# Graph-layer kernel: filling of the constant rows and masks, and the semaphore counts that publish them

A Trainium2 kernel in raw Bass, reviewed for correctness before it was run.

## The reference

~~~python
import numpy as np
import jax
import jax.numpy as jnp
def _softmax(x, axis=-1):
    return jax.nn.softmax(x, axis=axis)
def _gelu(x):
    return jax.nn.gelu(x, approximate=True)
def _silu(x):
    return jax.nn.silu(x)
def _sigmoid(x):
    return jax.nn.sigmoid(x)
def _layernorm(x, axis=-1, eps=1e-05):
    m = jnp.mean(x, axis=axis, keepdims=True)
    v = jnp.var(x, axis=axis, keepdims=True)
    return (x - m) / jnp.sqrt(v + eps)
def _scatter_add(tgt, idx, src, axis=0):
    return tgt.at[idx].add(src)
def _segment_sum(src, seg, n):
    return jax.ops.segment_sum(src, seg, n)
kernel_name = 'mk_gnn_resnorm_d1_gnn_r8_3713f8'
def setup_inputs(seed: int=0):
    np.random.seed(seed)
    _w = jnp.asarray
    def _rec_inputs():
        import jax
        import jax.numpy as jnp
        _gk = jax.random.key(seed)
        x = -0.000202 + 1 * jax.random.normal(jax.random.fold_in(_gk, 1), (6250, 128), jnp.float32)
        src = jax.random.randint(jax.random.fold_in(_gk, 2), (200000,), 0, 6250, jnp.int32)
        dst = jnp.minimum((6250 * jax.random.uniform(jax.random.fold_in(_gk, 3), (200000,)) ** 2.0).astype(jnp.int32), 49999)
        _o = jnp.argsort(dst, stable=True)
        src = src[_o]
        dst = dst[_o]
        edge_attr_64 = -7.08334e-05 + 0.999895 * jax.random.normal(jax.random.fold_in(_gk, 11), (200000, 64), jnp.float32)
        return (x, src, dst, edge_attr_64)
    x, src, dst, edge_attr_64 = _rec_inputs()
    def _L0_gnn_setup():
        import jax, jax.numpy as jnp
        import numpy as np
        N = 6250
        E = 75000
        HID = 128
        EDIM = 64
        BN_EPS = 1e-05
        key = jax.random.key(seed)
        ks = jax.random.split(key, 10)
        s = 1.0 / np.sqrt(HID)
        se = 1.0 / np.sqrt(EDIM)
        return {'x': jax.random.normal(ks[0], (N, HID), jnp.float32), 'edge_attr': jax.random.normal(ks[1], (E, EDIM), jnp.float32), 'We': jax.random.uniform(ks[2], (EDIM, HID), jnp.float32, -se, se), 'be': jnp.zeros((HID,), jnp.float32), 'W1': jax.random.uniform(ks[3], (HID, HID), jnp.float32, -s, s), 'b1': jnp.zeros((HID,), jnp.float32), 'W2': jax.random.uniform(ks[4], (HID, HID), jnp.float32, -s, s), 'b2': jnp.zeros((HID,), jnp.float32), 'gamma': jnp.ones((HID,), jnp.float32), 'beta': jnp.zeros((HID,), jnp.float32), 'eps': jnp.zeros((), jnp.float32), 'edge_index': jax.random.randint(ks[5], (2, E), 0, N, jnp.int32)}
    _L0_gnn_all = _L0_gnn_setup()
    _L0_gnn_in = {k: v for k, v in _L0_gnn_all.items() if k in ('We', 'be', 'W1', 'b1', 'W2', 'b2', 'gamma', 'beta', 'eps')}
    del _L0_gnn_all
    return {'x': x, 'src': src, 'dst': dst, 'edge_attr_64': edge_attr_64, 'L0_gnn_We': _L0_gnn_in['We'], 'L0_gnn_be': _L0_gnn_in['be'], 'L0_gnn_W1': _L0_gnn_in['W1'], 'L0_gnn_b1': _L0_gnn_in['b1'], 'L0_gnn_W2': _L0_gnn_in['W2'], 'L0_gnn_b2': _L0_gnn_in['b2'], 'L0_gnn_gamma': _L0_gnn_in['gamma'], 'L0_gnn_beta': _L0_gnn_in['beta'], 'L0_gnn_eps': _L0_gnn_in['eps']}
def reference(x, src, dst, edge_attr_64, L0_gnn_We, L0_gnn_be, L0_gnn_W1, L0_gnn_b1, L0_gnn_W2, L0_gnn_b2, L0_gnn_gamma, L0_gnn_beta, L0_gnn_eps):
    import jax
    import jax.numpy as jnp
    def _L0_gnn_ref(x, edge_attr, We, be, W1, b1, W2, b2, gamma, beta, eps, edge_index):
        import jax, jax.numpy as jnp
        import numpy as np
        N = 6250
        E = 75000
        HID = 128
        EDIM = 64
        BN_EPS = 1e-05
        src, dst = (edge_index[0], edge_index[1])
        msg = jax.nn.relu(x[src] + edge_attr @ We + be)
        aggr = jax.ops.segment_sum(msg, dst, num_segments=N)
        h = (1.0 + eps) * x + aggr
        h = jax.nn.relu(h @ W1 + b1) @ W2 + b2
        mu = jnp.mean(h, axis=0)
        var = jnp.var(h, axis=0)
        h = (h - mu) * jax.lax.rsqrt(var + BN_EPS) * gamma + beta
        return jax.nn.relu(h) + x
    edge_index = jnp.stack([src, dst])
    x = _layernorm(x + _L0_gnn_ref(x, edge_attr_64, L0_gnn_We, L0_gnn_be, L0_gnn_W1, L0_gnn_b1, L0_gnn_W2, L0_gnn_b2, L0_gnn_gamma, L0_gnn_beta, L0_gnn_eps, edge_index), axis=-1)
    return x
_drawn_inputs = setup_inputs
def setup_inputs(seed=0):
    import zlib
    import numpy as np
    out = dict(_drawn_inputs(seed))
    spreads = {'L0_gnn_be': (0.0, 0.1),
     'L0_gnn_b1': (0.0, 2.0),
     'L0_gnn_b2': (0.0, 2.0),
     'L0_gnn_gamma': (1.0, 0.2),
     'L0_gnn_beta': (0.0, 0.1)}
    factors = {}
    for name, (base, spread) in spreads.items():
        noise = np.random.default_rng([zlib.crc32(name.encode()), seed]).standard_normal(out[name].shape)
        drawn = base * np.exp(spread * noise) if base else spread * noise
        out[name] = jnp.asarray(drawn.astype(out[name].dtype))
    for name, factor in factors.items():
        out[name] = (out[name] * factor).astype(out[name].dtype)
    return out
~~~

## The kernel before

This version failed with a data race:

~~~text
RaceCondition: Serialization hazard (Pool instruction with Q7 core 4 writing SBUF partitions 64-79 then Pool instruction with Q7 core 0 writing SBUF partitions 64-79): the earlier instruction is Pool instruction #7 and engine Pool is only synchronized with Pool instructions through #4 when the current instruction issues; two Q7 cores both reading, or both writing, the same 16 SBUF partitions at the same time can corrupt data and hang the Pool engine (seen on trn2 hardware). Make the Pool engine wait for the earlier instruction's completion before it issues the current one.
Earlier instruction:
I-162 :  PL Iota out=[dt.int32@iota_i_set:[[64, 128], [1, 64]]] pattern=[[1, 64]] base=0 channel_multiplier=0  update:S[s_const]++1
Current instruction:
I-163 :  PL Memset out=[dt.float32@ea0_set+98304:[[1536, 1], [1, 1536]]] mode=Const constant=1065353216  update:S[s_const]++1
~~~

~~~python
import concourse.bass as bass
from concourse import mybir
from contextlib import ExitStack
def gine_layer_kernel(
    nc: bass.Bass,
    x: bass.AP,
    xt: bass.AP,
    src_loop: bass.AP,
    src_col: bass.AP,
    dst_tiles: bass.AP,
    dst_last: bass.AP,
    eat: bass.AP,
    we: bass.AP,
    be: bass.AP,
    w1: bass.AP,
    b1: bass.AP,
    w2: bass.AP,
    b2: bass.AP,
    gamma: bass.AP,
    beta: bass.AP,
    eps: bass.AP,
    out: bass.AP,
):
    fp32 = mybir.dt.float32
    i32 = mybir.dt.int32
    ALU = mybir.AluOpType
    ACT = mybir.ActivationFunctionType
    AX = mybir.AxisListType
    P = 128
    N, HID = x.shape
    EDIM, E = eat.shape
    K = EDIM + 1
    BN_EPS = LN_EPS = 1e-5
    GROUP = 4
    WIN = 64
    SLOTS = 6
    HALF = GROUP * SLOTS // 2
    ITERS = src_loop.shape[0] // 2
    FULL = E // P
    REST = E - FULL * P
    GE = GROUP * P
    LOOPED = ITERS * SLOTS
    LASTT = FULL - LOOPED * GROUP
    GROUPS = LOOPED + 1
    LASTG = LOOPED
    assert 0 <= LASTT < GROUP and REST > 0
    NBLK = -(-N // P)
    GBLK = -(-GROUPS // P)
    CH = 500
    CHUNKS = [(c, min(CH, N - c)) for c in range(0, N, CH)]
    BATCHES = [(0, 13), (13, 12), (25, 12), (37, 12)]
    assert BATCHES[-1][0] + BATCHES[-1][1] == NBLK
    BANK = 512
    WALL = -(-N // BANK)
    SPLIT = [(0, 7), (7, WALL)]
    ctx = ExitStack()
    with ctx:
        def sb(name, shape, dt=fp32):
            return ctx.enter_context(nc.sbuf_tensor(name, shape, dt))
        def sem(name):
            return ctx.enter_context(nc.semaphore(name))
        accT = sb("accT", [HID, N + WIN])
        xT = sb("xT", [HID, N])
        ea = [sb(f"ea{h}", [K, HALF * P]) for h in range(2)]
        xg = sb("xg", [P, SLOTS, GROUP, HID])
        pre = sb("pre", [P, 2, GROUP, HID])
        msg = sb("msg", [P, 2, GROUP, HID])
        hot = sb("hot", [P, 2, GROUP, WIN])
        idxb = [sb(f"idxb{h}", [P, HALF], i32) for h in range(2)]
        idx_last = sb("idx_last", [P, GROUP], i32)
        dsti = sb("dsti", [P, FULL + 1], i32)
        rel = sb("rel", [P, FULL + 1])
        least = sb("least", [P, GROUPS])
        leastT = sb("leastT", [P, GBLK])
        diag = sb("diag", [P, GBLK, P])
        base = sb("base", [P, GROUPS])
        basei = sb("basei", [P, GROUPS], i32)
        over = sb("over", [P, 2])
        overT = sb("overT", [1, 1])
        flag = sb("flag", [1, 1], i32)
        iota_i = sb("iota_i", [P, WIN], i32)
        iota = sb("iota", [P, WIN])
        ident = sb("ident", [P, P])
        ones = sb("ones", [P, P])
        wea = sb("wea", [K, HID])
        w1s = sb("w1s", [HID, HID])
        w2s = sb("w2s", [HID, HID])
        par = sb("par", [HID, 5])
        b1s, b2s, gms, bts, eps1 = (par[:, j:j + 1] for j in range(5))
        h1 = sb("h1", [HID, 2, BANK])
        bnst = sb("bnst", [HID, len(CHUNKS), 6])
        bn = sb("bn", [HID, 8])
        lnst = sb("lnst", [P, NBLK, 6])
        ln = sb("ln", [P, 6, NBLK])
        y = sb("y", [P, 2, 13, HID])
        hot_all = sb("hot_all", [P, N])
        iota_all = sb("iota_all", [P, N])
        g_idx = sb("g_idx", [P, 1], i32)
        g_ea = sb("g_ea", [K, P])
        g_xg = sb("g_xg", [P, HID])
        g_msg = sb("g_msg", [P, HID])
        g_dst = sb("g_dst", [P, 4])
        ps = ctx.enter_context(nc.psum_tensor("ps", [P, 8, BANK], fp32))
        def ps_lin(k):
            return ps[:, k, :].rearrange("p (t n) -> p t n", t=GROUP)
        def ps_win(k):
            return ps[:, 2 + k, 0:WIN]
        s_const = sem("s_const")
        s_apart = sem("s_apart")
        s_small = sem("s_small")
        s_dst = sem("s_dst")
        s_xt = sem("s_xt")
        s_ea = [sem("s_ea0"), sem("s_ea1")]
        s_idx = [sem("s_idx0"), sem("s_idx1")]
        s_xg = [sem(f"s_xg{g}") for g in range(SLOTS)]
        s_last = sem("s_last")
        s_pro = sem("s_pro")
        s_tr = sem("s_tr")
        s_init = sem("s_init")
        s_lin = sem("s_lin")
        s_pre = sem("s_pre")
        s_msg = sem("s_msg")
        s_hot = sem("s_hot")
        s_win = sem("s_win")
        s_acc = sem("s_acc")
        s_flag = sem("s_flag")
        g_const = sem("g_const")
        g_load = sem("g_load")
        g_gat = sem("g_gat")
        g_lin = sem("g_lin")
        g_vec = sem("g_vec")
        g_sum = sem("g_sum")
        s_agg = sem("s_agg")
        s_m1 = sem("s_m1")
        s_h1 = sem("s_h1")
        s_m2 = sem("s_m2")
        s_h2 = sem("s_h2")
        s_st = sem("s_st")
        s_bn = sem("s_bn")
        s_sd = sem("s_sd")
        s_relu = sem("s_relu")
        s_z = sem("s_z")
        s_zt = sem("s_zt")
        s_ln = sem("s_ln")
        s_lsd = sem("s_lsd")
        s_y = sem("s_y")
        s_out = sem("s_out")
        block = ctx.enter_context(nc.Block())
        def wait_apart(eng, semaphore, value):
            eng.wait_ge(semaphore, value)
            eng.sem_inc(s_apart, 1)
        LAST = [(j, P) for j in range(LASTT)] + [(LASTT, REST)]
        LAST_E0 = LASTG * GE
        @block.sync
        def _(sp):
            def load_half(i, h):
                sp.dma_start(idxb[h][:, :], src_loop[2 * i + h]).then_inc(s_idx[h], 16)
                sp.dma_start(ea[h][0:EDIM, :], eat[:, bass.ds((2 * i + h) * (HALF * P), HALF * P)])\
                  .then_inc(s_ea[h], 16)
            load_half(0, 0)
            sp.dma_start(dsti[:, 0:FULL], dst_tiles).then_inc(s_dst, 16)
            sp.dma_start(dsti[0:REST, FULL:FULL + 1], dst_last).then_inc(s_dst, 16)
            load_half(0, 1)
            for j, r in LAST:
                e0 = LAST_E0 + j * P
                sp.dma_start(idx_last[0:r, j:j + 1], src_col[e0:e0 + r, :]).then_inc(s_last, 16)
            with sp.Fori(1, ITERS) as i:
                for h in range(2):
                    for g in range(h * SLOTS // 2, (h + 1) * SLOTS // 2):
                        wait_apart(sp, s_xg[g], i * (16 * GROUP))
                    wait_apart(sp, s_lin, (i - 1) * SLOTS + (h + 1) * (SLOTS // 2))
                    load_half(i, h)
            sp.wait_ge(s_lin, (ITERS - 1) * SLOTS + SLOTS // 2)
            sp.dma_start(ea[0][0:EDIM, 0:E - LAST_E0], eat[:, LAST_E0:E]).then_inc(s_ea[0], 16)
            sp.wait_ge(s_flag, 1)
            many = sp.value_load(flag[0:1, 0:1], min_val=0, max_val=1)
            with sp.If(many > 0):
                def tile(t, r, n):
                    wait_apart(sp, g_sum, n * len(SPLIT))
                    sp.dma_start(g_idx[0:r, :], src_col[bass.ds(t * P, r), :]).then_inc(g_load, 16)
                    sp.dma_start(g_ea[0:EDIM, 0:r], eat[:, bass.ds(t * P, r)]).then_inc(g_load, 16)
                sp.dma_start(g_idx[0:P, :], src_col[0:P, :]).then_inc(g_load, 16)
                sp.dma_start(g_ea[0:EDIM, 0:P], eat[:, 0:P]).then_inc(g_load, 16)
                with sp.Fori(1, FULL) as t:
                    tile(t, P, t)
                tile(FULL, REST, FULL)
            for n, (b0, nb) in enumerate(BATCHES):
                sp.wait_ge(s_y, n + 1)
                whole = nb if (b0 + nb) * P <= N else nb - 1
                sp.dma_start(out[b0 * P:(b0 + whole) * P, :].rearrange("(b p) h -> p b h", p=P),
                             y[:, n % 2, 0:whole, :]).then_inc(s_out, 16)
                if whole < nb:
                    rows = N - (b0 + whole) * P
                    sp.dma_start(out[(b0 + whole) * P:N, :], y[0:rows, n % 2, whole, :]).then_inc(s_out, 16)
            sp.wait_ge(s_out, 16 * (len(BATCHES) + (N % P > 0)))
        @block.gpsimd
        def _(pool):
            pool.memset(ident[:, :], 0.0).then_inc(s_const, 1)
            pool.iota(iota_i[:, :], pattern=[[1, WIN]], base=0, channel_multiplier=0).then_inc(s_const, 1)
            for h in range(2):
                pool.memset(ea[h][EDIM:K, :], 1.0).then_inc(s_const, 1)
            pool.wait_ge(s_const, 4)
            pool.affine_select(out=ident[:, :], in_=ident[:, :], compare_op=ALU.not_equal, fill=1.0,
                               base=0, pattern=[[-1, P]], channel_multiplier=1).then_inc(s_const, 1)
            def gather(slot, j, rows, index, done):
                pool.indirect_dma_start(
                    out=xg[0:rows, slot, j, :], out_offset=None, in_=x,
                    in_offset=bass.IndirectOffsetOnAxis(ap=index, axis=0)).then_inc(done, 16)
            def iteration(i, first):
                for g in range(SLOTS):
                    h, at = divmod(g * GROUP, HALF)
                    if at == 0:
                        wait_apart(pool, s_idx[h], (i + 1) * 16)
                    if not first:
                        wait_apart(pool, s_pre, (i - 1) * SLOTS + g + 1)
                    for j in range(GROUP):
                        gather(g, j, P, idxb[h][:, at + j:at + j + 1], s_xg[g])
            iteration(0, True)
            with pool.Fori(1, ITERS) as i:
                iteration(i, False)
            pool.wait_ge(s_last, 16 * len(LAST))
            pool.wait_ge(s_pre, (ITERS - 1) * SLOTS + 1)
            for j, r in LAST:
                gather(0, j, r, idx_last[0:r, j:j + 1], s_xg[0])
            pool.wait_ge(s_flag, 1)
            many = pool.value_load(flag[0:1, 0:1], min_val=0, max_val=1)
            with pool.If(many > 0):
                pool.iota(iota_all[:, :].bitcast(i32), pattern=[[1, N]], base=0, channel_multiplier=0)\
                    .then_inc(g_const, 1)
                pool.memset(g_ea[EDIM:K, :], 1.0).then_inc(g_const, 1)
                def tile(r, n):
                    wait_apart(pool, g_load, (n + 1) * 32)
                    pool.indirect_dma_start(
                        out=g_xg[0:r, :], out_offset=None, in_=x,
                        in_offset=bass.IndirectOffsetOnAxis(ap=g_idx[0:r, :], axis=0)).then_inc(g_gat, 16)
                with pool.Fori(0, FULL) as t:
                    tile(P, t)
                tile(REST, FULL)
            pool.nop()
        @block.scalar
        def _(act):
            act.dma_start(wea[0:EDIM, :], we).then_inc(s_small, 16)
            act.dma_start(wea[EDIM:K, :], be).then_inc(s_small, 16)
            act.dma_start(eps1, eps.partition_broadcast(P)).then_inc(s_small, 16)
            act.dma_start(xT[:, :], xt).then_inc(s_xt, 16)
            for j, v in enumerate((b1, b2, gamma, beta)):
                act.dma_start(par[:, j:j + 1], v).then_inc(s_small, 16)
            act.dma_start(w1s[:, :], w1).then_inc(s_small, 16)
            act.dma_start(w2s[:, :], w2).then_inc(s_small, 16)
            act.wait_ge(s_xt, 16)
            act.wait_ge(s_pro, 1)
            act.activation(accT[:, 0:N], xT[:, :], ACT.Copy, scale=bn[:, 7:8]).then_inc(s_init, 1)
            def relu(n, k, shape=None):
                act.activation(msg[:, k, :, :], pre[:, k, :, :], ACT.Relu).then_inc(s_msg, 1)
            def iteration(i, first):
                for g in range(SLOTS):
                    n = i * SLOTS + g
                    act.wait_ge(s_pre, n + 1)
                    if not first or g >= 2:
                        act.wait_ge(s_win, n - 1)
                    relu(n, g % 2)
            iteration(0, True)
            with act.Fori(1, ITERS) as i:
                iteration(i, False)
            act.wait_ge(s_pre, LASTG + 1)
            act.wait_ge(s_win, LASTG - 1)
            k = LASTG % 2
            act.activation(msg[:, k, 0:LASTT, :], pre[:, k, 0:LASTT, :], ACT.Relu).then_inc(s_msg, 1)
            act.activation(msg[0:REST, k, LASTT, :], pre[0:REST, k, LASTT, :], ACT.Relu).then_inc(s_msg, 1)
            for c, (c0, w) in enumerate(CHUNKS):
                act.wait_ge(s_m1, c + 1)
                if c >= 2:
                    act.wait_ge(s_m2, c - 1)
                act.activation(h1[:, c % 2, 0:w], ps[:, c % 2, 0:w], ACT.Relu, bias=b1s).then_inc(s_h1, 1)
                if c >= 1:
                    p0, pw = CHUNKS[c - 1]
                    act.wait_ge(s_m2, c)
                    act.activation(accT[:, p0:p0 + pw], ps[:, 2 + (c - 1) % 2, 0:pw], ACT.Identity, bias=b2s)\
                       .then_inc(s_h2, 1)
            c = len(CHUNKS) - 1
            act.wait_ge(s_m2, c + 1)
            act.activation(accT[:, CHUNKS[c][0]:N], ps[:, 2 + c % 2, 0:CHUNKS[c][1]], ACT.Identity, bias=b2s)\
               .then_inc(s_h2, 1)
            act.wait_ge(s_bn, 1)
            act.activation(bn[:, 3:4], bn[:, 2:3], ACT.Sqrt).then_inc(s_sd, 1)
            act.wait_ge(s_bn, 2)
            for n, (b0, nb) in enumerate(BATCHES):
                a, b = b0 * P, min(N, (b0 + nb) * P)
                act.activation(accT[:, a:b], accT[:, a:b], ACT.Relu, scale=bn[:, 4:5], bias=bn[:, 6:7])\
                   .then_inc(s_relu, 1)
            for n, (b0, nb) in enumerate(BATCHES):
                act.wait_ge(s_ln, 2 * n + 1)
                act.activation(ln[:, 2, b0:b0 + nb], ln[:, 1, b0:b0 + nb], ACT.Sqrt).then_inc(s_lsd, 1)
                act.wait_ge(s_ln, 2 * n + 2)
                if n >= 2:
                    act.wait_ge(s_out, 16 * (n - 1))
                for b in range(b0, b0 + nb):
                    r = min(P, N - b * P)
                    last = act.activation(y[0:r, n % 2, b - b0, :],
                                          ps[0:r, 4 * (n % 2) + (b - b0) // 4, (b - b0) % 4 * P:((b - b0) % 4 + 1) * P],
                                          ACT.Identity, scale=ln[0:r, 3, b:b + 1], bias=ln[0:r, 4, b:b + 1])
                last.then_inc(s_y, 1)
        @block.vector
        def _(dve):
            done = [0]
            def step(ins):
                done[0] += 1
                ins.then_inc(s_pro, 1)
                dve.wait_ge(s_pro, done[0])
            dve.wait_ge(s_small, 16 * 9)
            step(dve.tensor_scalar_add(bn[:, 7:8], eps1, 1.0))
            dve.memset(accT[:, N:N + WIN], 0.0).then_inc(s_init, 1)
            dve.memset(ones[:, :], 1.0)
            dve.memset(leastT[:, :], 0.0)
            dve.wait_ge(s_dst, 32)
            step(dve.memset(least[:, LASTG:GROUPS], float(N)))
            dve.tensor_copy(rel[0:REST, FULL:FULL + 1], dsti[0:REST, FULL:FULL + 1])
            step(dve.tensor_copy(rel[:, 0:FULL], dsti[:, 0:FULL]))
            dve.tensor_reduce(least[:, 0:LOOPED], rel[:, 0:LOOPED * GROUP].rearrange("p (g t) -> p g t", t=GROUP),
                              AX.X, ALU.min)
            if LASTT:
                step(dve.tensor_reduce(least[:, LASTG:GROUPS], rel[:, LOOPED * GROUP:FULL], AX.X, ALU.min))
            step(dve.tensor_tensor(least[0:REST, LASTG:GROUPS], least[0:REST, LASTG:GROUPS],
                                   rel[0:REST, FULL:FULL + 1], ALU.min))
            dve.nop().then_inc(s_tr, 1)
            dve.wait_ge(s_tr, 2)
            for b in range(GBLK):
                w = min(P, GROUPS - b * P)
                last = dve.tensor_reduce(leastT[0:w, b:b + 1], ps[0:w, b, 0:P], AX.X, ALU.min)
            step(last)
            dve.wait_ge(s_const, 5)
            for b in range(GBLK):
                last = dve.tensor_scalar(diag[:, b, :], ident[:, :], leastT[:, b:b + 1], None, ALU.mult)
            last.then_inc(s_tr, 1)
            dve.wait_ge(s_tr, 4)
            step(dve.tensor_copy(base[:, :], ps[:, 4, 0:GROUPS]))
            dve.tensor_copy(basei[:, :], base[:, :])
            dve.tensor_copy(iota[:, :], iota_i[:, :])
            v = rel[:, 0:LOOPED * GROUP].rearrange("p (g t) -> p g t", t=GROUP)
            dve.tensor_tensor(v, v, base[:, 0:LOOPED].unsqueeze(2).to_broadcast([P, LOOPED, GROUP]), ALU.subtract)
            if LASTT:
                dve.tensor_scalar(rel[:, LOOPED * GROUP:FULL], rel[:, LOOPED * GROUP:FULL],
                                  base[:, LASTG:GROUPS], None, ALU.subtract)
            step(dve.tensor_scalar(rel[0:REST, FULL:FULL + 1], rel[0:REST, FULL:FULL + 1],
                                   base[0:REST, LASTG:GROUPS], None, ALU.subtract))
            step(dve.tensor_reduce(over[:, 0:1], rel[:, 0:FULL], AX.X, ALU.max))
            step(dve.tensor_tensor(over[0:REST, 0:1], over[0:REST, 0:1], rel[0:REST, FULL:FULL + 1], ALU.max))
            dve.nop().then_inc(s_tr, 1)
            dve.wait_ge(s_tr, 6)
            step(dve.tensor_reduce(overT[0:1, 0:1], ps[0:1, 5, 0:P], AX.X, ALU.max))
            dve.tensor_scalar(flag[0:1, 0:1], overT[0:1, 0:1], float(WIN), None, ALU.is_ge).then_inc(s_flag, 1)
            dve.nop().then_inc(s_tr, 1)
            def one_hot(n, k, first):
                if not first:
                    dve.wait_ge(s_win, n - 1)
                t0 = n * GROUP
                dve.tensor_tensor(
                    hot[:, k, :, :],
                    rel[:, bass.ds(t0, GROUP)].unsqueeze(2).to_broadcast([P, GROUP, WIN]),
                    iota[:, :].unsqueeze(1).to_broadcast([P, GROUP, WIN]), ALU.is_equal).then_inc(s_hot, 1)
            def add_x(i, g, n, first):
                dve.wait_ge(s_lin, n + 1)
                dve.wait_ge(s_xg[g], (i + 1) * (16 * GROUP))
                if not first:
                    dve.wait_ge(s_msg, n - 1)
                dve.tensor_tensor(pre[:, g % 2, :, :], ps_lin(g % 2), xg[:, g, :, :], ALU.add).then_inc(s_pre, 1)
            def add_window(n, k, first=False):
                at = dve.value_load(basei[0:1, bass.ds(n, 1)], min_val=0, max_val=N - 1)
                dve.wait_ge(s_win, n + 1)
                if not first:
                    dve.wait_ge(s_acc, n)
                dve.tensor_tensor(accT[:, bass.ds(at, WIN)], accT[:, bass.ds(at, WIN)], ps_win(k), ALU.add)\
                   .then_inc(s_acc, 1)
            def iteration(i, first):
                for g in range(SLOTS):
                    n = i * SLOTS + g
                    one_hot(n, g % 2, first and g < 2)
                    add_x(i, g, n, first and g < 2)
                    if not first or g >= 1:
                        if first and g == 1:
                            dve.wait_ge(s_init, 2)
                        add_window(n - 1, (g - 1) % 2, first and g == 1)
            iteration(0, True)
            with dve.Fori(1, ITERS) as i:
                iteration(i, False)
            n, k = LASTG, LASTG % 2
            dve.wait_ge(s_win, n - 1)
            for j, r in LAST:
                last = dve.tensor_scalar(hot[0:r, k, j, :], iota[0:r, :], rel[0:r, LOOPED * GROUP + j:LOOPED * GROUP + j + 1],
                                         None, ALU.is_equal)
            last.then_inc(s_hot, 1)
            dve.wait_ge(s_lin, n + 1)
            dve.wait_ge(s_xg[0], ITERS * (16 * GROUP) + 16 * len(LAST))
            dve.wait_ge(s_msg, n - 1)
            for j, r in LAST:
                last = dve.tensor_tensor(pre[0:r, k, j, :], ps_lin(k)[0:r, j, :], xg[0:r, 0, j, :], ALU.add)
            last.then_inc(s_pre, 1)
            add_window(n - 1, (n - 1) % 2)
            add_window(n, k)
            dve.wait_ge(s_acc, GROUPS)
            many = dve.value_load(flag[0:1, 0:1], min_val=0, max_val=1)
            with dve.If(many > 0):
                dve.wait_ge(g_const, 2)
                dve.tensor_copy(iota_all[:, :], iota_all[:, :].bitcast(i32)).then_inc(g_const, 1)
                dve.wait_ge(g_const, 3)
                STEPS = 8
                def tile(t, g, r, n):
                    def wait(k):
                        dve.wait_ge(g_vec, n * STEPS + k)
                    dve.tensor_scalar(g_dst[0:r, 0:1], rel[0:r, bass.ds(t, 1)], float(WIN), None, ALU.is_ge)\
                       .then_inc(g_vec, 1)
                    dve.tensor_scalar(g_dst[0:r, 1:2], rel[0:r, bass.ds(t, 1)], base[0:r, bass.ds(g, 1)], 1.0,
                                      ALU.add, ALU.add).then_inc(g_vec, 1)
                    wait(2)
                    dve.tensor_tensor(g_dst[0:r, 2:3], g_dst[0:r, 0:1], g_dst[0:r, 1:2], ALU.mult).then_inc(g_vec, 1)
                    wait(3)
                    dve.tensor_scalar_add(g_dst[0:r, 3:4], g_dst[0:r, 2:3], -1.0).then_inc(g_vec, 1)
                    wait(4)
                    dve.tensor_scalar(hot_all[0:r, :], iota_all[0:r, :], g_dst[0:r, 3:4], None, ALU.is_equal)
                    dve.wait_ge(g_lin, n + 1)
                    dve.wait_ge(g_gat, (n + 1) * 16)
                    dve.tensor_tensor(g_msg[0:r, :], ps[0:r, 7, 0:HID], g_xg[0:r, :], ALU.add).then_inc(g_vec, 1)
                    wait(5)
                    dve.tensor_scalar_max(g_msg[0:r, :], g_msg[0:r, :], 0.0).then_inc(g_vec, 1)
                    for m, (a, b) in enumerate(SPLIT):
                        dve.wait_ge(g_sum, n * len(SPLIT) + m + 1)
                        c0, c1 = a * BANK, min(N, b * BANK)
                        dve.tensor_tensor(accT[:, c0:c1], accT[:, c0:c1],
                                          ps[:, 0:b - a, :].rearrange("p a n -> p (a n)")[:, 0:c1 - c0], ALU.add)\
                           .then_inc(g_vec, 1)
                    wait(STEPS)
                with dve.Fori(0, LOOPED) as g:
                    for j in range(GROUP):
                        tile(g * GROUP + j, g, P, g * GROUP + j)
                for j, r in LAST:
                    tile(LOOPED * GROUP + j, LASTG, r, LOOPED * GROUP + j)
            dve.nop().then_inc(s_agg, 1)
            for c, (c0, w) in enumerate(CHUNKS):
                dve.wait_ge(s_h2, c + 1)
                dve.bn_stats(bnst[:, c, :], accT[:, c0:c0 + w]).then_inc(s_st, 1)
            dve.wait_ge(s_st, len(CHUNKS))
            done[0] = len(CHUNKS)
            def stat(ins):
                done[0] += 1
                ins.then_inc(s_st, 1)
                dve.wait_ge(s_st, done[0])
            stat(dve.bn_aggr(bn[:, 0:2], bnst[:, :, :].rearrange("p a b -> p (a b)")))
            dve.tensor_scalar_add(bn[:, 2:3], bn[:, 1:2], BN_EPS).then_inc(s_bn, 1)
            dve.wait_ge(s_sd, 1)
            stat(dve.reciprocal(bn[:, 5:6], bn[:, 3:4]))
            stat(dve.tensor_tensor(bn[:, 4:5], bn[:, 5:6], gms, ALU.mult))
            stat(dve.tensor_tensor(bn[:, 2:3], bn[:, 4:5], bn[:, 0:1], ALU.mult))
            dve.tensor_tensor(bn[:, 6:7], bts, bn[:, 2:3], ALU.subtract).then_inc(s_bn, 1)
            def residual(n):
                b0, nb = BATCHES[n]
                a, b = b0 * P, min(N, (b0 + nb) * P)
                dve.wait_ge(s_relu, n + 1)
                dve.scalar_tensor_tensor(out=accT[:, a:b], in0=xT[:, a:b], scalar=2.0, in1=accT[:, a:b],
                                         op0=ALU.mult, op1=ALU.add).then_inc(s_z, 1)
            residual(0)
            for n, (b0, nb) in enumerate(BATCHES):
                if n + 1 < len(BATCHES):
                    residual(n + 1)
                dve.wait_ge(s_zt, n + 1)
                for b in range(b0, b0 + nb):
                    r = min(P, N - b * P)
                    last = dve.bn_stats(lnst[0:r, b, :],
                                        ps[0:r, 4 * (n % 2) + (b - b0) // 4, (b - b0) % 4 * P:((b - b0) % 4 + 1) * P])
                stat(last)
                me, qe, mo, qo = (lnst[:, b0:b0 + nb, j] for j in (1, 2, 4, 5))
                m, v, t, u, w = (ln[:, j, b0:b0 + nb] for j in (0, 1, 5, 3, 4))
                dve.tensor_tensor(m, me, mo, ALU.add)
                dve.tensor_tensor(t, me, mo, ALU.subtract)
                stat(dve.tensor_tensor(v, qe, qo, ALU.add))
                stat(dve.scalar_tensor_tensor(out=t, in0=t, scalar=0.25, in1=t, op0=ALU.mult, op1=ALU.mult))
                stat(dve.scalar_tensor_tensor(out=v, in0=v, scalar=1.0 / HID, in1=t, op0=ALU.mult, op1=ALU.add))
                stat(dve.tensor_scalar_add(v, v, LN_EPS))
                dve.nop().then_inc(s_ln, 1)
                dve.wait_ge(s_lsd, n + 1)
                stat(dve.reciprocal(u, ln[:, 2, b0:b0 + nb]))
                dve.scalar_tensor_tensor(out=w, in0=m, scalar=-0.5, in1=u, op0=ALU.mult, op1=ALU.mult)\
                   .then_inc(s_ln, 1)
        @block.tensor
        def _(pe):
            pe.wait_ge(s_const, 5)
            pe.wait_ge(s_tr, 1)
            for b in range(GBLK):
                w = min(P, GROUPS - b * P)
                last = pe.transpose(ps[0:w, b, 0:P], least[:, b * P:b * P + w], ident[:, :])
            last.then_inc(s_tr, 1)
            pe.wait_ge(s_tr, 3)
            for b in range(GBLK):
                w = min(P, GROUPS - b * P)
                last = pe.matmul(ps[:, 4, b * P:b * P + w], ones[:, :], diag[:, b, 0:w], start=True, stop=True)
            last.then_inc(s_tr, 1)
            pe.wait_ge(s_tr, 5)
            pe.transpose(ps[0:1, 5, 0:P], over[:, 0:1], ident[:, :]).then_inc(s_tr, 1)
            pe.wait_ge(s_small, 16 * 9)
            pe.wait_ge(s_tr, 7)
            def linear(h, at, k, tiles):
                for j, r in tiles:
                    last = pe.matmul(ps_lin(k)[0:r, j, :], ea[h][:, (at + j) * P:(at + j) * P + r], wea[:, :],
                                     start=True, stop=True)
                last.then_inc(s_lin, 1)
            def window(k, tiles):
                for j, r in tiles:
                    last = pe.matmul(ps_win(k), msg[0:r, k, j, :], hot[0:r, k, j, :],
                                     start=(j == 0), stop=(j == len(tiles) - 1))
                last.then_inc(s_win, 1)
            ALL = [(j, P) for j in range(GROUP)]
            def window_of(n, k, first):
                pe.wait_ge(s_msg, n + 1)
                pe.wait_ge(s_hot, n + 1)
                if not first:
                    pe.wait_ge(s_acc, n - 1)
                window(k, ALL)
            def iteration(i, first):
                for g in range(SLOTS):
                    n = i * SLOTS + g
                    h, at = divmod(g * GROUP, HALF)
                    if at == 0:
                        pe.wait_ge(s_ea[h], (i + 1) * 16)
                    if not first or g >= 2:
                        pe.wait_ge(s_pre, n - 1)
                    linear(h, at, g % 2, ALL)
                    if not first or g >= 1:
                        window_of(n - 1, (g - 1) % 2, first and g < 3)
            iteration(0, True)
            with pe.Fori(1, ITERS) as i:
                iteration(i, False)
            pe.wait_ge(s_ea[0], (ITERS + 1) * 16)
            pe.wait_ge(s_pre, LASTG - 1)
            linear(0, 0, LASTG % 2, LAST)
            window_of(LASTG - 1, (LASTG - 1) % 2, False)
            pe.wait_ge(s_msg, LASTG + 2)
            pe.wait_ge(s_hot, LASTG + 1)
            pe.wait_ge(s_acc, LASTG - 1)
            window(LASTG % 2, LAST)
            pe.wait_ge(s_flag, 1)
            many = pe.value_load(flag[0:1, 0:1], min_val=0, max_val=1)
            with pe.If(many > 0):
                pe.wait_ge(g_const, 3)
                STEPS = 8
                def tile(r, n, first):
                    pe.wait_ge(g_load, (n + 1) * 32)
                    if not first:
                        pe.wait_ge(g_vec, n * STEPS)
                    pe.matmul(ps[0:r, 7, 0:HID], g_ea[:, 0:r], wea[:, :], start=True, stop=True).then_inc(g_lin, 1)
                    pe.wait_ge(g_vec, n * STEPS + 6)
                    for m, (a, b) in enumerate(SPLIT):
                        if m:
                            pe.wait_ge(g_vec, n * STEPS + 6 + m)
                        for q in range(a, b):
                            w = min(BANK, N - q * BANK)
                            last = pe.matmul(ps[:, q - a, 0:w], g_msg[0:r, :], hot_all[0:r, q * BANK:q * BANK + w],
                                             start=True, stop=True)
                        last.then_inc(g_sum, 1)
                tile(P, 0, True)
                with pe.Fori(1, FULL) as t:
                    tile(P, t, False)
                tile(REST, FULL, False)
            pe.wait_ge(s_agg, 1)
            for c, (c0, w) in enumerate(CHUNKS):
                if c >= 2:
                    pe.wait_ge(s_h1, c - 1)
                pe.matmul(ps[:, c % 2, 0:w], w1s[:, :], accT[:, c0:c0 + w], start=True, stop=True).then_inc(s_m1, 1)
                if c >= 1:
                    p0, pw = CHUNKS[c - 1]
                    pe.wait_ge(s_h1, c)
                    if c >= 3:
                        pe.wait_ge(s_h2, c - 2)
                    pe.matmul(ps[:, 2 + (c - 1) % 2, 0:pw], w2s[:, :], h1[:, (c - 1) % 2, 0:pw],
                              start=True, stop=True).then_inc(s_m2, 1)
            c = len(CHUNKS) - 1
            pe.wait_ge(s_h1, c + 1)
            pe.wait_ge(s_h2, c - 1)
            pe.matmul(ps[:, 2 + c % 2, 0:CHUNKS[c][1]], w2s[:, :], h1[:, c % 2, 0:CHUNKS[c][1]],
                      start=True, stop=True).then_inc(s_m2, 1)
            pe.wait_ge(s_h2, len(CHUNKS))
            for n, (b0, nb) in enumerate(BATCHES):
                pe.wait_ge(s_z, n + 1)
                if n >= 2:
                    pe.wait_ge(s_y, n - 1)
                for b in range(b0, b0 + nb):
                    r = min(P, N - b * P)
                    last = pe.transpose(
                        ps[0:r, 4 * (n % 2) + (b - b0) // 4, (b - b0) % 4 * P:((b - b0) % 4 + 1) * P],
                        accT[:, b * P:b * P + r], ident[:, :])
                last.then_inc(s_zt, 1)
def kernel(**inputs):
    import numpy as _np
    import concourse.bacc as _bacc
    from concourse import mybir as _mybir
    from concourse.bass_utils import run_bass_kernel_spmd as _run
    P, HALF = 128, 12
    a = {k: _np.asarray(v) for k, v in inputs.items()}
    x, src, dst, ea = a["x"], a["src"], a["dst"], a["edge_attr_64"]
    E = src.shape[0]
    full = E // P
    halves = full // (2 * HALF) * 2
    col = lambda v: v.reshape(-1, 1)
    data = {
        "x": x,
        "xt": x.T,
        "src_loop": src[:halves * HALF * P].reshape(halves, HALF, P).transpose(0, 2, 1),
        "src_col": col(src),
        "dst_tiles": dst[:full * P].reshape(full, P).T,
        "dst_last": col(dst[full * P:]),
        "eat": ea.T,
        "we": a["L0_gnn_We"],
        "be": a["L0_gnn_be"].reshape(1, -1),
        "w1": a["L0_gnn_W1"],
        "b1": col(a["L0_gnn_b1"]),
        "w2": a["L0_gnn_W2"],
        "b2": col(a["L0_gnn_b2"]),
        "gamma": col(a["L0_gnn_gamma"]),
        "beta": col(a["L0_gnn_beta"]),
        "eps": a["L0_gnn_eps"].reshape(1, 1),
    }
    nc = _bacc.Bacc("TRN2", target_bir_lowering=False, num_devices=1)
    arrays, args = {}, []
    for name, v in data.items():
        v = _np.ascontiguousarray(v)
        arrays[f"in_{name}"] = v
        args.append(nc.dram_tensor(f"in_{name}", v.shape, _mybir.dt.from_np(v.dtype), kind="ExternalInput").ap())
    args.append(nc.dram_tensor("out", x.shape, _mybir.dt.float32, kind="ExternalOutput").ap())
    gine_layer_kernel(nc, *args)
    r = _run(nc, [arrays], core_ids=[0])
    return r.results[0]["out"]
~~~

## The change

The bias of the edge projection is folded into the matmul through a row of ones at partition 64 of `ea[0]`, `ea[1]` and, for the fallback path, `g_ea`. The change moves these single-partition fills from the Pool engine to the Vector engine, so that every remaining Pool compute instruction starts at partition 0 and each Q7 core stays on its own partitions. The `s_const` thresholds fall from 4 and 5 to 2 and 3. PE sees the rows of ones of `ea[0]` and `ea[1]` through the prologue handshake it already has with the Vector engine.

~~~diff
--- before.py
+++ after.py
@@ -196,11 +196,9 @@
         @block.gpsimd
         def _(pool):
             pool.memset(ident[:, :], 0.0).then_inc(s_const, 1)
             pool.iota(iota_i[:, :], pattern=[[1, WIN]], base=0, channel_multiplier=0).then_inc(s_const, 1)
-            for h in range(2):
-                pool.memset(ea[h][EDIM:K, :], 1.0).then_inc(s_const, 1)
-            pool.wait_ge(s_const, 4)
+            pool.wait_ge(s_const, 2)
             pool.affine_select(out=ident[:, :], in_=ident[:, :], compare_op=ALU.not_equal, fill=1.0,
                                base=0, pattern=[[-1, P]], channel_multiplier=1).then_inc(s_const, 1)
             def gather(slot, j, rows, index, done):
                 pool.indirect_dma_start(
@@ -226,9 +224,8 @@
             many = pool.value_load(flag[0:1, 0:1], min_val=0, max_val=1)
             with pool.If(many > 0):
                 pool.iota(iota_all[:, :].bitcast(i32), pattern=[[1, N]], base=0, channel_multiplier=0)\
                     .then_inc(g_const, 1)
-                pool.memset(g_ea[EDIM:K, :], 1.0).then_inc(g_const, 1)
                 def tile(r, n):
                     wait_apart(pool, g_load, (n + 1) * 32)
                     pool.indirect_dma_start(
                         out=g_xg[0:r, :], out_offset=None, in_=x,
@@ -306,8 +303,10 @@
             def step(ins):
                 done[0] += 1
                 ins.then_inc(s_pro, 1)
                 dve.wait_ge(s_pro, done[0])
+            for h in range(2):
+                dve.memset(ea[h][EDIM:K, :], 1.0)
             dve.wait_ge(s_small, 16 * 9)
             step(dve.tensor_scalar_add(bn[:, 7:8], eps1, 1.0))
             dve.memset(accT[:, N:N + WIN], 0.0).then_inc(s_init, 1)
             dve.memset(ones[:, :], 1.0)
@@ -327,9 +326,9 @@
             for b in range(GBLK):
                 w = min(P, GROUPS - b * P)
                 last = dve.tensor_reduce(leastT[0:w, b:b + 1], ps[0:w, b, 0:P], AX.X, ALU.min)
             step(last)
-            dve.wait_ge(s_const, 5)
+            dve.wait_ge(s_const, 3)
             for b in range(GBLK):
                 last = dve.tensor_scalar(diag[:, b, :], ident[:, :], leastT[:, b:b + 1], None, ALU.mult)
             last.then_inc(s_tr, 1)
             dve.wait_ge(s_tr, 4)
@@ -399,8 +398,9 @@
             add_window(n, k)
             dve.wait_ge(s_acc, GROUPS)
             many = dve.value_load(flag[0:1, 0:1], min_val=0, max_val=1)
             with dve.If(many > 0):
+                dve.memset(g_ea[EDIM:K, :], 1.0).then_inc(g_const, 1)
                 dve.wait_ge(g_const, 2)
                 dve.tensor_copy(iota_all[:, :], iota_all[:, :].bitcast(i32)).then_inc(g_const, 1)
                 dve.wait_ge(g_const, 3)
                 STEPS = 8
@@ -481,9 +481,9 @@
                 dve.scalar_tensor_tensor(out=w, in0=m, scalar=-0.5, in1=u, op0=ALU.mult, op1=ALU.mult)\
                    .then_inc(s_ln, 1)
         @block.tensor
         def _(pe):
-            pe.wait_ge(s_const, 5)
+            pe.wait_ge(s_const, 3)
             pe.wait_ge(s_tr, 1)
             for b in range(GBLK):
                 w = min(P, GROUPS - b * P)
                 last = pe.transpose(ps[0:w, b, 0:P], least[:, b * P:b * P + w], ident[:, :])
~~~

## The check

The check is the build for the chip, then a run in the instruction-level simulator with its race detector on. The run must end, and the outputs must be finite and agree with the reference within bounds. The ways it can end:

A. it passes
B. a data race: two accesses to the same memory (SBUF, PSUM or DRAM) that nothing orders, a PSUM bank conflict among them
C. a semaphore race: a wait that different increments can meet, or an increment or clear that is not ordered with a wait and can change what the wait sees
D. deadlock or hang: instructions wait on each other for ever, whether the build finds the cycle, the simulator stops, or the run times out
E. NaN or inf turns up in an output or on the way
F. wrong values: finite, but they differ from the reference by more than the check allows
G. a read of memory that was never written or still holds another tile's data, or an access out of bounds
H. the build refuses the kernel: no space, an operand or instruction that the hardware rules do not allow, or a check of the builder such as low-precision accumulation
I. the chip stops the program with an error

## The review, before the run

Numbers used: E=200000, FULL=1562, REST=64, ITERS=65, LOOPED=390, LASTT=2, GROUPS=391, NBLK=49.

**Pool.** The unconditional compute instructions left are the `ident` memset, the `iota_i` iota and `affine_select`. All cover partitions 0–127, so core k always serves 16k–16k+15. The write of partitions 64–79 by core 0 is gone. `affine_select` updates `ident` in place behind `pool.wait_ge(s_const, 2)`, which needs both earlier increments. It is not waited on before the first gather. That matters only if index reads by an indirect DMA are charged to other cores than the partition owners.

**`s_const`.** The increments are 1, 2 and 3, all from Pool. Both outside waits ask for 3 (`dve.wait_ge(s_const, 3)`, `pe.wait_ge(s_const, 3)`). No wait still asks for 4 or 5.

**Rows of ones.** `dve.memset(ea[h][EDIM:K, :], 1.0)` carries no increment. It precedes every `step(...)` in the in-order Vector stream, and each step waits on `s_pro`. PE runs `linear` only after `pe.wait_ge(s_tr, 7)`, whose last increment follows those waits. `ones` already depends on the same ordering. Loads write `ea[h][0:EDIM, :]`, partitions 0–63, so they neither overlap nor erase row 64.

**Fallback.** `g_const` gets one increment from the Pool iota and one from the DVE memset. The wait for 2 needs both, and the copy makes 3. The branch should not run: near node 6250 there are about 16 edges per node, so 512 edges span about 32 nodes against WIN=64.

**Main loop.**
- `ps_lin`: `linear(n)` waits `s_pre >= n-1`, so the bank's previous reader is done.
- `hot` and `msg` wait `s_win >= n-1`. `pre` waits `s_msg >= n-1`. Window banks wait for the matching `s_acc`.
- `xg`: a slot is refilled only after its `s_pre`. Four gathers give 64 per trip; the tail waits 4160+48.
- `ea` and `idxb` reloads wait on `s_lin` and `s_xg`, so no later load can fill an earlier count.
- The DVE/PE/ACT waits always point to the same or older groups; no cycle was found.
- The tail load is 320 columns, matching reads of 128+128+64.
- `accT` has 64 spare columns and `base` is at most 6249, so windows stay inside.

**MLP and batch norm.** There are 13 chunks. The two-bank alternation is covered by `s_h1`, `s_m2` and `s_h2`. The algebra matches the reference, including 2x plus the ReLU before the layer norm.

**Least trusted: the output tail.** `act.wait_ge(s_out, 16 * (n - 1))` protects reuse of `y`. At n=2 it waits for 16 while the stores of batches 0 and 1 may both be in flight on `s_out`. The Trainium skill's page "DMA: Bandwidth & Descriptors" says that increments of two in-flight DMAs can together fill such a count. In practice batch 0's store starts a whole batch of ACT work earlier and should have landed. A detector strict about ambiguous increments could still object. The diff does not touch this code.

**Unwritten rows.** The last block has 106 rows, but `lnst[:, b0:b0 + nb, j]` reads all 128 partitions. Rows 106–127 of block 48 hold NaN, which spreads into `ln`. The operations work lane by lane, and the final activation reads only `ln[0:r, ...]`, so no NaN reaches `out`. Only a check on every intermediate would stop it.

The changed lines close the reported hazard and leave no consumer unordered. What remains is older code in the tail and the strictness of the tools.

Chances: A 0.63, B 0.09, C 0.12, D 0.02, E 0.06, F 0.03, G 0.03, H 0.01, I 0.01.

Forecast: A

## The result

The version failed with a semaphore race.

~~~text
SemaphoreRace: Activation (I-587) waits for semaphore $146 s_out >= 16, which can be met by SP (I-150) (incremented it to 16) and also by SP (I-152) (incremented it to 32): on hardware the wait may pass after either.
~~~

## The repair

A later version passed the same check. Against the failing version:

~~~diff
--- before.py
+++ after.py
@@ -144,7 +144,7 @@
         s_ln = sem("s_ln")
         s_lsd = sem("s_lsd")
         s_y = sem("s_y")
-        s_out = sem("s_out")
+        s_out = [sem(f"s_out{n}") for n in range(len(BATCHES))]
         block = ctx.enter_context(nc.Block())
         def wait_apart(eng, semaphore, value):
             eng.wait_ge(semaphore, value)
@@ -188,11 +188,12 @@
                 sp.wait_ge(s_y, n + 1)
                 whole = nb if (b0 + nb) * P <= N else nb - 1
                 sp.dma_start(out[b0 * P:(b0 + whole) * P, :].rearrange("(b p) h -> p b h", p=P),
-                             y[:, n % 2, 0:whole, :]).then_inc(s_out, 16)
+                             y[:, n % 2, 0:whole, :]).then_inc(s_out[n], 16)
                 if whole < nb:
                     rows = N - (b0 + whole) * P
-                    sp.dma_start(out[(b0 + whole) * P:N, :], y[0:rows, n % 2, whole, :]).then_inc(s_out, 16)
-            sp.wait_ge(s_out, 16 * (len(BATCHES) + (N % P > 0)))
+                    sp.dma_start(out[(b0 + whole) * P:N, :], y[0:rows, n % 2, whole, :]).then_inc(s_out[n], 16)
+            for n in range(len(BATCHES)):
+                sp.wait_ge(s_out[n], 16 if n + 1 < len(BATCHES) or N % P == 0 else 32)
         @block.gpsimd
         def _(pool):
             pool.memset(ident[:, :], 0.0).then_inc(s_const, 1)
@@ -290,7 +291,7 @@
                 act.activation(ln[:, 2, b0:b0 + nb], ln[:, 1, b0:b0 + nb], ACT.Sqrt).then_inc(s_lsd, 1)
                 act.wait_ge(s_ln, 2 * n + 2)
                 if n >= 2:
-                    act.wait_ge(s_out, 16 * (n - 1))
+                    act.wait_ge(s_out[n - 2], 16)
                 for b in range(b0, b0 + nb):
                     r = min(P, N - b * P)
                     last = act.activation(y[0:r, n % 2, b - b0, :],
@@ -310,6 +311,7 @@
             step(dve.tensor_scalar_add(bn[:, 7:8], eps1, 1.0))
             dve.memset(accT[:, N:N + WIN], 0.0).then_inc(s_init, 1)
             dve.memset(ones[:, :], 1.0)
+            dve.memset(lnst[:, NBLK - 1, :], 0.0)
             dve.memset(leastT[:, :], 0.0)
             dve.wait_ge(s_dst, 32)
             step(dve.memset(least[:, LASTG:GROUPS], float(N)))
~~~

## Which parts matter

Each of these was run through the same check:

- only the part of the repair at lines 313 to 313 (from `dve.memset(leastT[:, :], 0.0)`) of the failing version: failed with a semaphore race, as before
- the repair without its part at lines 313 to 313 (from `dve.memset(leastT[:, :], 0.0)`) of the failing version: read memory that it had not written, or went out of bounds ("RuntimeError: Attempt to read data for sbuf tensor lnst (id: 38) accessed memory that's partially uninitialized")

## Why

The fault is a shared completion semaphore on the output tail, which the change does not touch. SP stores each batch of `y` with `.then_inc(s_out, 16)` and waits only for `s_y` before issuing the next store. It waits for stores to land only after the last one has been issued. ACT guards the reuse of a `y` half with `act.wait_ge(s_out, 16 * (n - 1))`.

The value 16 identifies the trip. The ACT wait runs only for `n >= 2`, so it asks for 16 at n=2 and 32 at n=3. I-587 is therefore the n=2 wait. The increment to 16 (I-150) is batch 0's store and the increment to 32 (I-152) is batch 1's store.

The order of events is as follows:
1. ACT finishes batch 0 and raises `s_y` to 1. SP issues store 0, which reads `y[:, 0]`.
2. ACT finishes batch 1 and raises `s_y` to 2. SP issues store 1, which reads `y[:, 1]`. Nothing has waited for store 0.
3. At n=2 ACT waits for `s_out >= 16`, meaning that store 0 is done, before it writes `y[:, 0]` again.

Both stores can be in flight at step 3. The Trainium skill, "DMA: Bandwidth & Descriptors", says that a DMA's 16 is a sum of +1s from engines that finish independently, with 16 engines for a 128-partition transfer. Fifteen increments from store 0 and one from store 1 also make 16, while one engine has not finished store 0. The n=3 wait for 32 has the same shape, with stores 0, 1 and 2 behind it. The message names only the n=2 wait.

The repair makes `s_out` a list with one semaphore per batch. ACT waits for `s_out[n - 2]` to reach 16, and only store n-2 increments that semaphore, by exactly 16. The wait can be met in one way only and means that the store has landed. This cures the ordering and does not merely silence the check. The final SP loop is the counterpart: 16 for batches 0 to 2, and 32 for the last batch, which has two stores. The old final wait for 80 was already unambiguous, since it was the sum of all five stores.

The line `dve.memset(lnst[:, NBLK - 1, :], 0.0)` has nothing to do with the race. Alone, it left the semaphore race as before. It removes a second fault. Block 48 has 6250 − 48·128 = 106 rows, so `dve.bn_stats(lnst[0:r, b, :], ...)` leaves 22 partitions unwritten, and `lnst[:, b0:b0 + nb, j]` then reads all 128. The repair without this line failed on a read of `lnst`, which the code reads only through such views. Both parts are needed to pass.

The Pool-to-DVE moves and the new `s_const` counts do not figure in the message. The later version passed without altering them.

Two things are not settled. The runs show that the semaphore race is reported ahead of the `lnst` read, but not why. No run shows a wait that actually passed early.

## On a chip

The semaphore race is a real hazard on a chip: the Trainium skill, "DMA: Bandwidth & Descriptors", reports that two in-flight DMAs sharing one semaphore let such a wait pass early on trn2. Here ACT could then overwrite `y[:, 0]` while store 0 still reads it, putting batch 2's values into output rows of batch 0; store 0 starts a whole batch of ACT work earlier, so it would probably be rare (not run). By the code, the unwritten `lnst` rows stay in partitions 106–127 and are never stored, so that second fault should not change `out` (not run).

## The review in hindsight

The review found the cause and still forecast A. It quoted `act.wait_ge(s_out, 16 * (n - 1))`, said that two stores could fill the count together, and gave C 0.12.

The step that went wrong is: "In practice batch 0's store starts a whole batch of ACT work earlier and should have landed." That is an argument from timing, where the check asks for an ordering. Between the two stores SP has only `sp.wait_ge(s_y, n + 1)`, which says nothing about store 0, so the ambiguity was already proven from the code.

"The diff does not touch this code" is true, but it is no evidence that this code is sound. The earlier failure came from the Pool prologue, at I-163, and so gave no evidence about the tail.

The review also found the unwritten `lnst` rows, with the right numbers, and dismissed them with "Only a check on every intermediate would stop it." Once the race was gone, the simulator refused a read of `lnst` itself, as partially uninitialized memory, whatever became of the values.

## What to carry to other kernels

When several DMAs increment one semaphore, the later ones issued without a wait for the earlier ones to land, and a wait asks for less than the sum of all the increments that may have been issued by then, give each in-flight buffer its own semaphore; that an earlier transfer should have finished by then is not an order. When a change repairs a failure reported early in a kernel, review the later code as untested, because another fault may wait there. Where a ragged last tile writes fewer rows than a later whole-tile read covers, fill the rest first, even if the results of those rows are never used.
